# A change to a kernel

A Trainium2 kernel in raw Bass. Each change is traced through the code before it is run; then its result is given, and at the end why.

## The inputs

The reference program's inputs, by name, type and shape:

~~~text
L0_attn_x: float32 [16, 256, 128]
L0_attn_W_qkv: float32 [384, 128]
L0_attn_W_out: float32 [128, 128]
L0_ffn_centroids: float32 [16, 128]
L0_ffn_expert_biases: float32 [16]
L0_ffn_Wr: float32 [16, 128, 128]
L0_ffn_br: float32 [16, 128]
L0_ffn_Ws: float32 [2, 128, 128]
L0_ffn_bs: float32 [2, 128]
L1_attn_ln_gamma: float32 [128]
L1_attn_ln_beta: float32 [128]
L1_attn_w_qkv: float32 [128, 3072]
L1_attn_w_out: float32 [1024, 128]
L1_ffn_w1_w: float32 [512, 128]
L1_ffn_w1_s: float32 [512]
L1_ffn_w2_w: float32 [512, 128]
L1_ffn_w2_s: float32 [512]
L1_ffn_h1_w: float32 [512, 512]
L1_ffn_h1_s: float32 [512]
L1_ffn_h2_w: float32 [512, 512]
L1_ffn_h2_s: float32 [512]
L1_ffn_w3_w: float32 [128, 512]
L1_ffn_w3_s: float32 [128]
~~~

## The kernel

This version passes the check below. Parts that the changes do not touch are left out, as marked.

~~~python
import concourse.bass as bass
from concourse import mybir
from contextlib import ExitStack
def block_kernel(nc, x, w, const, out):
    F32 = mybir.dt.float32
    F32R = mybir.dt.float32r
    U32 = mybir.dt.uint32
    ALU = mybir.AluOpType
    ACT = mybir.ActivationFunctionType
    AX = mybir.AxisListType
    P = 128
    SEQS, LEN, E = x.shape
# ... lines 13 to 28 left out
    CHUNKS = 4
# ... lines 30 to 32 left out
    with ctx:
# ... lines 34 to 154 left out
        bank = [ctx.enter_context(nc.psum_tensor(f"bank{b}", [P, BLK], F32)) for b in range(8)]
# ... lines 156 to 186 left out
        def i_is(i, *ns):
            return isinstance(i, int) and i in ns
# ... lines 189 to 478 left out
        z_chain, z_stats, z_ve, z_rstd, z_xn, z_tp, z_xnT = (
            sem(n) for n in ("z_chain", "z_stats", "z_ve", "z_rstd", "z_xn", "z_tp", "z_xnT"))
# ... lines 481 to 490 left out
        EARLY_CHUNKS = 2
        FIRST_TURNS = 2 * CHUNKS - EARLY_CHUNKS
        def first_normed(c, k):
            if c < EARLY_CHUNKS:
                return zxn[:, c, k, :]
            return xg[:, 2 * (c - EARLY_CHUNKS) + k // 4, k % 4 * P:(k % 4 + 1) * P]
        def first_apply_vector(dve, c):
            dve.wait_ge(z_rstd, c + 1)
            for k in range(CHUNK):
                ins = nc.vector.tensor_scalar(first_normed(c, k), X[:, c * CHUNK + k, :],
                                              zmv[:, c % 2, k, 0:1], zrstd[:, c % 2, k:k + 1],
                                              ALU.subtract, ALU.mult)
            ins.then_inc(z_xn, 1)
# ... lines 504 to 516 left out
        def first_turn_scalar(act, c):
# ... lines 518 to 520 left out
            ins.then_inc(z_xnT, 1)
        def late_turn_tensor(pe, c, half):
            pe.wait_ge(z_xn, c + 1)
            pe.wait_ge(z_xnT, EARLY_CHUNKS + 2 * (c - EARLY_CHUNKS) + half)
            for k in range(4 * half, 4 * half + 4):
                ins = nc.tensor.transpose(Y[:, k % 4 * P:(k % 4 + 1) * P], first_normed(c, k), ident[:, :])
            ins.then_inc(z_tp, 1)
        def late_turn_scalar(act, c, half):
            act.wait_ge(z_tp, EARLY_CHUNKS + 2 * (c - EARLY_CHUNKS) + half + 1)
            nc.scalar.activation(XnT[:, (2 * c + half) * BLK:(2 * c + half + 1) * BLK], Y[:, :], ACT.Copy)\
                .then_inc(z_xnT, 1)
# ... lines 532 to 1024 left out
        def _(sp):
# ... lines 1026 to 1038 left out
            for c in range(EARLY_CHUNKS, CHUNKS):
# ... lines 1040 to 1064 left out
        def _(pool):
# ... lines 1066 to 1068 left out
            for c in range(EARLY_CHUNKS):
                first_rstd_pool(pool, c)
            pool.wait_ge(z_xnT, 1)
            pool_xT(pool, LA, 0, 0)
            pool_xT(pool, LA, 1, 1)
            first_rstd_pool(pool, EARLY_CHUNKS)
            def la_step(i, p):
# ... lines 1076 to 1078 left out
                if i_is(i, 0):
                    first_rstd_pool(pool, EARLY_CHUNKS + 1)
                if i_is(i, 2):
                    pool.wait_ge(z_xnT, FIRST_TURNS)
# ... lines 1083 to 1131 left out
                if kind == "v":
                    continue
                sa_rope_pool(pool, 0, 0, a, kind)
                if (a, kind) in SA_FIRST_ROUNDS:
                    norm_pool(pool, 2, SEQS - 1, SA_FIRST_ROUNDS.index((a, kind)))
            def sa_step(i, p):
                more = not (i_is(i, SEQS - 1))
                for a in range(QUADS):
                    two = behind(i, 2)
                    if a == 0 and two is not None:
                        rstd_pool(pool, 3, two, 0)
                    if a == 1 and two is not None:
                        residual_pool(pool, 3, two)
                    if a == 2 and two is not None:
                        rstd_pool(pool, 3, two, 1)
                    if a == SA_INPUT_SLOT and not i_is(i, SEQS - 2, SEQS - 1):
                        sa_input_pool(pool, i + 2, p)
                    if i_is(i, SEQS - 1):
                        if a == 0:
                            pool.wait_ge(s_w[FFN], 16 * 7)
                            pool.wait_ge(c_junit, SEQS * UNITS_S)
                            pool.wait_ge(c_exp, QUAD * QUADS * (SEQS - 1))
                        ffn_weights_pool(pool, WEIGHT_SLOTS[a][:1])
                    sa_norm_pool(pool, i, a, 0)
                    if i_is(i, SEQS - 1):
                        ffn_weights_pool(pool, WEIGHT_SLOTS[a][1:])
                    if more:
                        sa_rope_pool(pool, i + 1, 1 - p, a, "q")
                    if more:
                        sa_rope_pool(pool, i + 1, 1 - p, a, "k")
            over_sequences(pool, sa_step, 4)
            for i in (SEQS - 2, SEQS - 1):
                for k in range(ROUNDS[3]):
                    norm_pool(pool, 3, i, k)
            def ffn_step(i, p):
                if not (i_is(i, 0)):
                    norm_pool(pool, 4, i - 1, 0)
            over_sequences(pool, ffn_step)
            norm_pool(pool, 4, SEQS - 1, 0)
        @block.vector
        def _(dve):
            chains = [Chain(dve, v_chain[r], n) for r, n in enumerate(
                (norm_marks(0), norm_marks(1), norm_marks(2), norm_marks(3), norm_marks(4)))]
            def run_piece(r, pieces, k, i, p):
                ch = chains[r]
                if k == 0:
                    ch.begin(i)
                ch.i = i
                pieces[k](i, p)
                if k == len(pieces) - 1:
                    ch.end()
            nc.vector.memset(va.rearrange("p a t c -> p (a t c)"), 0.0).then_inc(s_va, 1)
            nc.vector.memset(state.rearrange("p h c -> p (h c)"), 0.0).then_inc(s_va, 1)
            dve.wait_ge(s_va, 2)
            nc.vector.memset(va.rearrange("p a t (h c) -> p (a t h) c", c=HW)[:, :, LA_D:VA], 1.0).then_inc(s_va, 1)
            for c in range(EARLY_CHUNKS):
                first_stats_vector(dve, c)
            for c in range(EARLY_CHUNKS):
                first_apply_vector(dve, c)
            first_stats_vector(dve, EARLY_CHUNKS)
            dve.wait_ge(s_const, 16 * 7)
            for part in range(2):
                la_feat_vector(dve, 0, 0, part)
            n1 = norm_vector(dve, 1, chains[1], lambda p: Yt)
            def la_step(i, p):
                more, live = not i_is(i, SEQS - 1, SEQS), not i_is(i, SEQS)
                if not i_is(i, 0):
                    la_state_vector(dve, i - 1)
                if more:
                    la_feat_vector(dve, i + 1, 1 - p, 0)
                if not i_is(i, 0):
                    la_divide_vector(dve, i - 1, 0)
                if i_is(i, 0):
                    first_apply_vector(dve, EARLY_CHUNKS)
                if not i_is(i, 0, 1, 2):
                    run_piece(1, n1, 3, i - LA_TURN_LAG, 1 - p)
                if live:
                    for g in range(1, LA_GROUPS):
                        la_mask_vector(dve, i, 0, g)
                if more:
# ... lines 1212 to 1217 stand in the diff
                    la_divide_vector(dve, i - 1, 1)
                if not i_is(i, 0, 1):
                    run_piece(1, n1, 1, i - LA_LAG, p)
                if live:
                    for g in range(1, LA_GROUPS):
# ... lines 1223 to 1230 stand in the diff
                if i_is(i, 3):
                    dve.wait_ge(s_wsh, 1)
                    dve.wait_ge(s_ident, 16)
                    nc.vector.scalar_tensor_tensor(Wsh[:, :], Wsh[:, :], 0.5, ident[:, :], ALU.mult, ALU.add)\
                        .then_inc(s_wsh, 1)
            over_sequences(dve, la_step, 4)
            rch = Chain(dve, b_rch, MOE_ROUTER_MARKS)
            rch.begin(0)
            dve.wait_ge(s_gp, 2)
            for part in range(MOE_EXP_PART):
                moe_router_vector(dve, rch, 0, 0, part)
            la_state_vector(dve, SEQS - 1)
            la_divide_vector(dve, SEQS - 1, 0)
            run_piece(1, n1, 3, SEQS - 3, 1)
            for part in range(MOE_EXP_PART, MOE_ROUTER_PARTS):
                moe_router_vector(dve, rch, 0, 0, part)
            rch.end()
            run_piece(1, n1, 0, SEQS - 2, 0)
            la_divide_vector(dve, SEQS - 1, 1)
            run_piece(1, n1, 1, SEQS - 2, 0)
            moe_low_vector(dve, 0, 0)
            moe_scaled_vector(dve, 0, 0)
            moe_scaled_vector(dve, 0, 1)
            run_piece(1, n1, 2, SEQS - 2, 0)
            moe_scaled_vector(dve, 0, 2)
            run_piece(1, n1, 3, SEQS - 2, 0)
            rch.begin(1)
            for part in range(MOE_EXP_PART):
                moe_router_vector(dve, rch, 1, 1, part)
            n2 = norm_vector(dve, 2, chains[2], moe_y, XPAIRS, fine=True)
            def moe_step(i, p):
                for what, part in MOE_ORDER:
                    if what == "norm":
                        if not i_is(i, 0):
                            if i_is(i, 1) and part == len(n2) - 1:
                                dve.wait_ge(n_tp[1], SEQS)
                            run_piece(2, n2, part, i - 1, 1 - p)
                        elif part in MOE_LAST_NORM:
                            run_piece(1, n1, MOE_LAST_NORM.index(part), SEQS - 1, 1)
                    if what == "early" and not i_is(i, SEQS - 2, SEQS - 1):
                        if part == 0:
                            rch.begin(i + 2)
                        rch.i = i + 2
                        moe_router_vector(dve, rch, i + 2, p, part)
                    if what == "late" and not i_is(i, SEQS - 1):
                        rch.i = i + 1
                        moe_router_vector(dve, rch, i + 1, 1 - p, part)
                    if what == "pair":
                        moe_scaled_vector(dve, i, part)
                    if what == "low" and not i_is(i, SEQS - 1):
                        moe_low_vector(dve, i + 1, 1 - p)
                    if what == "next" and not i_is(i, SEQS - 1):
                        moe_scaled_vector(dve, i + 1, part)
            over_sequences(dve, moe_step)
            for a, kind in FIRST_UNITS:
                if kind == "v":
                    continue
                for part in range(2):
                    sa_rope_vector(dve, 0, a, kind, first_bank(a, kind), part)
                if (a, kind) in SA_FIRST_PIECES:
                    k = SA_FIRST_PIECES.index((a, kind))
                    for piece in ((k // 2 * 3, k // 2 * 3 + 1) if k % 2 == 0 else (k // 2 * 3 + 2,)):
                        run_piece(2, n2, piece, SEQS - 1, 1)
            ffn_row_vector(dve)
            ffn_ternary_vector(dve)
            n3 = norm_vector(dve, 3, chains[3], lambda p: ysb, T)
            def sa_step(i, p):
                for a in range(QUADS):
                    last = before(i, p, a)
                    more = not i_is(i, SEQS - 1)
                    for j in range(2):
                        sa_max_vector(dve, i, a, j)
                    if last:
                        for j in range(2, 4):
                            sa_turn_vector(dve, last[0], last[2], j)
                    for j in range(2, 4):
                        sa_max_vector(dve, i, a, j)
                    sa_rec_vector(dve, i, a, 0)
                    if more:
                        for part in range(2):
                            sa_rope_vector(dve, i + 1, a, "q", UB_["q"], part)
                    sa_rec_vector(dve, i, a, 1)
                    if more:
                        for part in range(2):
                            sa_rope_vector(dve, i + 1, a, "k", UB_["k"], part)
                    else:
                        if a == QUADS - 1:
                            ffn_input_vector(dve, 0)
                        ffn_weights_vector(dve, WEIGHT_SLOTS[a])
                    k, back = SA_PIECES[a]
                    of = behind(i, back)
                    if of is not None:
                        run_piece(3, n3, k, of, p if back == 2 else 1 - p)
            over_sequences(dve, sa_step, 4)
            for j in range(2, 4):
                sa_turn_vector(dve, SEQS - 1, QUADS - 1, j)
            nc.vector.tensor_scalar(s1h[:, :], fs[:, 0, :], 0.5, None, ALU.mult).then_inc(s_fs, 1)
            dve.wait_ge(s_fs, 1)
            nc.vector.tensor_tensor(s12[:, :], s1h[:, :], fs[:, 1, :], ALU.mult).then_inc(s_fs, 1)
            dve.wait_ge(s_fs, 2)
            run_piece(3, n3, 1, SEQS - 2, 0)
            ffn_in_vector(dve, 0)
            for k in range(2, len(n3)):
                run_piece(3, n3, k, SEQS - 2, 0)
            for k in range(2):
                run_piece(3, n3, k, SEQS - 1, 1)
            n4 = norm_vector(dve, 4, chains[4], lambda p: yf[:, p, :, :])
            def ffn_step(i, p):
                more, behind = not i_is(i, SEQS - 1), not i_is(i, 0)
                if i_is(i, 0):
                    ffn_input_vector(dve, 1)
                for m in range(2):
                    dve.wait_ge(d_a1, 2 * i + m + 1)
                    if m == 0:
                        dve.wait_ge(d_m2, reached(2 * i))
                    ffn_split_vector(dve, i, m, f1, f1S, d_fhi, d_fs)
                if i_is(i, 0):
                    for k in range(2, len(n3)):
                        run_piece(3, n3, k, SEQS - 1, 1)
                if more:
                    ffn_in_vector(dve, i + 1)
                if behind:
                    ffn_out_vector(dve, i - 1, 1 - p)
                    run_piece(4, n4, 0, i - 1, 1 - p)
                if not i_is(i, SEQS - 2, SEQS - 1):
                    ffn_input_vector(dve, i + 2)
                if behind:
                    run_piece(4, n4, 1, i - 1, 1 - p)
            over_sequences(dve, ffn_step)
            ffn_out_vector(dve, SEQS - 1, 1)
            for k in range(len(n4)):
                run_piece(4, n4, k, SEQS - 1, 1)
        @block.scalar
        def _(act):
            for c in range(EARLY_CHUNKS):
                first_turn_scalar(act, c)
            act.wait_ge(s_va, 3)
            la_exp_scalar(act, 0)
            la_v_scalar(act, 0, 0)
            la_blocks_scalar(act, 0, 0)
            def la_step(i, p):
                more, live = not i_is(i, SEQS - 1, SEQS), not i_is(i, SEQS)
                if more:
                    la_exp_scalar(act, i + 1)
                if live:
                    la_mask_scalar(act, i, 0)
                if more:
# ... lines 1378 to 1385 stand in the diff
                    la_blocks_scalar(act, i + 1, 1 - p)
                if live:
# ... lines 1388 to 1398 stand in the diff
            moe_router_scalar(act, 0, 0)
            la_sums_scalar(act, SEQS - 1, 1)
            norm_scalar(act, 1, SEQS - 3, TB[:, 0:LEN])
            moe_gates_scalar(act, 0, 0)
            la_turn_scalar(act, SEQS - 1)
            norm_scalar(act, 1, SEQS - 2, TB[:, 0:LEN])
            act.wait_ge(s_w[SA], 16 * 4)
            moe_far_scalar(act, 0, FAR)
            moe_router_scalar(act, 1, 1)
            def moe_step(i, p):
                more = not i_is(i, SEQS - 1, SEQS)
                if not i_is(i, 0, 1):
                    norm_scalar(act, 2, i - 2)
                if i_is(i, 1):
                    norm_scalar(act, 1, SEQS - 1)
                if more:
                    moe_gates_scalar(act, i + 1, 1 - p)
                if not i_is(i, SEQS):
                    moe_far_scalar(act, i, 4 + FAR)
                if not i_is(i, SEQS - 2, SEQS - 1, SEQS):
                    moe_router_scalar(act, i + 2, p)
                if more:
                    moe_far_scalar(act, i + 1, FAR)
                if i_is(i, 0, 1, 2):
                    ffn_excess_scalar(act, SEQS - 3 + i, 1 - p)
            over_sequences(act, moe_step, 4)
            moe_step(SEQS, 0)
            for a in range(QUADS):
                sa_v_scalar(act, 0, 0, a, first_bank(a, "v"))
            norm_scalar(act, 2, SEQS - 1)
            def sa_step(i, p):
                for a in range(QUADS):
                    last = before(i, p, a)
                    for j in range(QUAD):
                        sa_exp_scalar(act, i, a, j)
                        if j == 1 and not i_is(i, SEQS - 1):
                            sa_v_scalar(act, i + 1, 1 - p, a, UB_["v"])
                    sa_norm_scalar(act, i, a, 1)
                    if a == SA_NT_SLOT and behind(i, 2) is not None:
                        norm_scalar(act, 3, i - 2, out_bank(i)[:, 0:LEN])
                    for j in range(2, 4):
                        sa_norm_scalar(act, i, a, j)
                    if a in SA_Y_SLOTS and not i_is(i, 0):
                        sa_out_scalar(act, i - 1, SA_Y_SLOTS.index(a), out_bank(i))
                    for j in range(2):
                        sa_turn_scalar(act, i, a, j)
                    if last:
                        sa_pv_scalar(act, *last)
            over_sequences(act, sa_step, 4)
            act.wait_ge(s_fs, 2)
            ffn_in_scalar(act, 0)
            sa_pv_scalar(act, SEQS - 1, 1, QUADS - 1)
            act.wait_ge(c_y, T * SEQS)
            for t in range(T):
                sa_out_scalar(act, SEQS - 1, t, VB[:, t * E:(t + 1) * E])
            def gelu(i, product, dst, written, done):
                for m in range(2):
                    act.wait_ge(written, 2 * i + m + 1)
                    for k in range(2):
                        ob = 2 * m + k
                        ins = nc.scalar.activation(dst[:, ob, :], HB[m][:, k * LEN:(k + 1) * LEN], ACT.Gelu,
                                                   scale=fs[:, 2 + product, ob:ob + 1])
                    ins.then_inc(done, 1)
            def ffn_step(i, p):
                act.wait_ge(d_fs, reached(2 * i))
                gelu(i, 0, f1, d_m1, d_a1)
                if i_is(i, 0):
                    norm_scalar(act, 3, SEQS - 2)
                if not (i_is(i, SEQS - 1)):
                    ffn_in_scalar(act, i + 1)
                if i_is(i, 0):
                    norm_scalar(act, 3, SEQS - 1)
                act.wait_ge(d_y, reached(i))
                gelu(i, 1, f2, d_m2, d_a2)
            over_sequences(act, ffn_step)
        @block.tensor
        def _(pe):
            pe.wait_ge(s_ident, 16)
            for c in range(EARLY_CHUNKS):
                first_turn_tensor(pe, c)
            pe.wait_ge(s_w[LA], 32)
            la_qk_tensor(pe, 0, 0)
            la_v_tensor(pe, 0, 0)
            la_qk_tensor(pe, 1, 1)
            pe.wait_ge(z_xnT, EARLY_CHUNKS)
            def la_step(i, p):
                more, live = not i_is(i, SEQS - 1, SEQS), not i_is(i, SEQS)
                if live:
                    la_scores_tensor(pe, i, p, 0)
                if more:
# ... lines 1489 to 1502 stand in the diff
                    la_scores_tensor(pe, i, p, 1)
                if i_is(i, SEQS - 1):
                    pe.wait_ge(s_w[MOE], 16 * 4)
                    pe.wait_ge(a_feat, SEQS)
                    moe_router_tensor(pe, 0, 0)
# ... lines 1508 to 1520 stand in the diff
            over_sequences(pe, la_step, 4)
            la_sums_tensor(pe, SEQS - 1, 1, 1)
            pe.wait_ge(a_state, SEQS)
            norm_tensor(pe, 1, SEQS - 3, TB)
            la_out_tensor(pe, SEQS - 2)
            la_back_tensor(pe, SEQS - 1, 1)
            moe_gates_tensor(pe, 0, 0)
            pe.wait_ge(n_xnT[1], SEQS - 2)
            la_turn_tensor(pe, SEQS - 1)
            pe.wait_ge(s_wsh, 2)
            pe.wait_ge(s_sel, 1)
            pe.wait_ge(s_brlo, 1)
            for k in range(FAR):
                moe_spread_tensor(pe, 0, 0, k)
            la_out_tensor(pe, SEQS - 1)
            norm_tensor(pe, 1, SEQS - 2, TB)
            pe.wait_ge(n_xnT[1], SEQS - 1)
            moe_spread_tensor(pe, 0, 0, FAR)
            moe_router_tensor(pe, 1, 1)
            def moe_step(i, p):
                more = not i_is(i, SEQS - 1)
                moe_shared_tensor(pe, i, p)
                for k in range(XPAIRS):
                    moe_pair_tensor(pe, i, p, k)
                    if k < 4:
                        moe_spread_tensor(pe, i, p, k + 4)
                    elif more:
                        moe_spread_tensor(pe, i + 1, 1 - p, k - 4)
                    if k == 0 and i_is(i, 1):
                        norm_tensor(pe, 1, SEQS - 1)
                    if k == 0 and not i_is(i, 0, 1):
                        if i_is(i, 2):
                            pe.wait_ge(n_xnT[1], SEQS)
                        norm_tensor(pe, 2, i - 2)
                    if k == 2 and more:
                        moe_gates_tensor(pe, i + 1, 1 - p)
                    if k == 4 and not i_is(i, SEQS - 2, SEQS - 1):
                        moe_router_tensor(pe, i + 2, p)
            over_sequences(pe, moe_step, 4)
            norm_tensor(pe, 2, SEQS - 2)
            pe.wait_ge(c_w, BLOCKS)
            for a, kind in FIRST_UNITS:
                sa_first_wait(pe, a, kind)
                for p in range(2):
                    if first_bank(a, kind) is YB_M[p]:
                        pe.wait_ge(n_yn[2], SEQS - 1 + p)
                sa_unit_tensor(pe, 0, 0, a, kind, first_bank(a, kind))
            norm_tensor(pe, 2, SEQS - 1)
            pe.wait_ge(c_jv, ROPES)
            pe.wait_ge(c_js, VS)
            pe.wait_ge(n_xnT[2], SEQS)
            ffn_count_tensor(pe)
            def sa_step(i, p):
                for a in range(QUADS):
                    n = i * QUADS + a
                    last = before(i, p, a)
                    more = not i_is(i, SEQS - 1)
                    if more or a == 0:
                        sa_scores_tensor(pe, i, p, a)
                    if last:
                        sa_turn_tensor(pe, last[0], last[2], 2)
                        if not more and a - 1 in SA_Y_SLOTS:
                            pe.wait_ge(y_ready[SA], T * (i - 1) + SA_Y_SLOTS.index(a - 1) + 1)
                        sa_turn_tensor(pe, last[0], last[2], 3)
                    if i_is(i, 0) and a == 0:
                        pe.wait_ge(d_ternary, 1)
                    if more:
                        pe.wait_ge(c_pta, reached(2 * n))
                        sa_unit_tensor(pe, i + 1, 1 - p, a, "v", UB_["v"])
                    if last:
                        sa_pv_tensor(pe, *last, 0)
                    if more:
                        pe.wait_ge(c_ptv, reached(2 * (n - 1) + 1))
                        sa_unit_tensor(pe, i + 1, 1 - p, a, "q", UB_["q"])
                        pe.wait_ge(c_ptv, reached(2 * (n - 1) + 2))
                        sa_unit_tensor(pe, i + 1, 1 - p, a, "k", UB_["k"])
                    if last:
                        sa_pv_tensor(pe, *last, 1)
                    if a in SA_Y_SLOTS and not i_is(i, 0):
                        if more:
# ... lines 1601 to 1721 left out
~~~

## The check

Each version is built for the chip and then run in the instruction-level simulator with its race detector on. The run must end, and the outputs must be finite and agree with the reference within bounds. A version can fail by a data race, a semaphore race, a deadlock, NaN or inf, wrong values, a read of memory that it has not written, or a refusal by the build. The simulator fills memory that was never written with NaN and refuses most reads of bytes that still belong to an earlier tile. The race detector takes semaphore waits and drains, with what follows from them, as order. Queue order serves between TensorE's matmuls and transposes, except in the row-tile case below; on another engine it does not order a compute instruction's write after an earlier compute instruction's read, whatever the distance. It also counts as data races, when nothing orders them, two engines on one PSUM bank and 32-partition quadrant, reads included; two matmuls from different row tiles of one tiling mode into one bank and quadrant; and two Pool instructions in which different Q7 cores both read or both write the same 16 partitions, the cores being counted from each operand's start partition. A wait on an engine's compute instruction covers its earlier compute instructions. Most reads of SBUF or PSUM bytes last written under another tensor's name are refused, padding included.

## Change 1, to the kernel above

~~~diff
--- before.py
+++ after.py
@@ -1212,6 +1212,8 @@
                     la_feat_vector(dve, i + 1, 1 - p, 1)
                 if i_is(i, 0):
                     first_stats_vector(dve, EARLY_CHUNKS + 1)
+                if i_is(i, 1):
+                    first_apply_vector(dve, EARLY_CHUNKS + 1)
                 if not i_is(i, 0, 1):
                     run_piece(1, n1, 0, i - LA_LAG, p)
                 if not i_is(i, 0):
@@ -1223,8 +1225,6 @@
                         la_mask_vector(dve, i, 1, g)
                 if not i_is(i, 0, 1):
                     run_piece(1, n1, 2, i - LA_LAG, p)
-                if i_is(i, 0):
-                    first_apply_vector(dve, EARLY_CHUNKS + 1)
                 if i_is(i, 2):
                     dve.wait_ge(s_w[MOE], 16 * 4)
                     nc.vector.tensor_tensor(Wsh[:, :], WsT[:, 0, :], WsT[:, 1, :], ALU.add).then_inc(s_wsh, 1)
@@ -1378,8 +1378,8 @@
                     la_v_scalar(act, i + 1, 1 - p)
                 if not i_is(i, 0):
                     la_sums_scalar(act, i - 1, 1)
-                if i_is(i, 0, 1):
-                    late_turn_scalar(act, EARLY_CHUNKS + i, 0)
+                if i_is(i, 0):
+                    late_turn_scalar(act, EARLY_CHUNKS, 0)
                 if not i_is(i, 0, 1, 2):
                     norm_scalar(act, 1, i - LA_TURN_LAG, TB[:, 0:LEN])
                 if more:
@@ -1388,11 +1388,15 @@
                     la_mask_scalar(act, i, 1)
                 if not i_is(i, 0):
                     la_turn_scalar(act, i - 1)
-                if i_is(i, 0, 1):
-                    late_turn_scalar(act, EARLY_CHUNKS + i, 1)
+                if i_is(i, 0):
+                    late_turn_scalar(act, EARLY_CHUNKS, 1)
+                if i_is(i, 1):
+                    late_turn_scalar(act, EARLY_CHUNKS + 1, 0)
                 if live:
                     la_ktok_scalar(act, i)
                     la_sums_scalar(act, i, 0)
+                if i_is(i, 1):
+                    late_turn_scalar(act, EARLY_CHUNKS + 1, 1)
                 if not i_is(i, 0, 1, 2):
                     ffn_excess_scalar(act, i - LA_LAG - 1, 1 - p)
             over_sequences(act, la_step, 4)
@@ -1489,14 +1493,16 @@
                     la_v_tensor(pe, i + 1, 1 - p)
                 if not i_is(i, 0):
                     la_sums_tensor(pe, i - 1, 1 - p, 1)
+                if i_is(i, 2):
+                    pe.wait_ge(z_xnT, FIRST_TURNS)
                 if not i_is(i, 0, 1):
                     la_out_tensor(pe, i - 2)
                 if not i_is(i, 0, 1, 2):
                     pe.wait_ge(a_va, at_most_all(i + 2))
                     pe.wait_ge(a_state, i)
                     norm_tensor(pe, 1, i - LA_TURN_LAG, TB)
-                if i_is(i, 0, 1):
-                    late_turn_tensor(pe, EARLY_CHUNKS + i, 0)
+                if i_is(i, 0):
+                    late_turn_tensor(pe, EARLY_CHUNKS, 0)
                 if not i_is(i, 0):
                     la_back_tensor(pe, i - 1, 1)
                 if live:
@@ -1508,13 +1514,17 @@
                 if not i_is(i, 0):
                     pe.wait_ge(n_xnT[1], reached(i - LA_TURN_LAG + 1))
                     la_turn_tensor(pe, i - 1)
-                if i_is(i, 0, 1):
-                    late_turn_tensor(pe, EARLY_CHUNKS + i, 1)
+                if i_is(i, 0):
+                    late_turn_tensor(pe, EARLY_CHUNKS, 1)
+                if i_is(i, 1):
+                    late_turn_tensor(pe, EARLY_CHUNKS + 1, 0)
                 if live:
                     la_sums_tensor(pe, i, p, 0)
                     la_ktok_tensor(pe, i, p)
                 if not i_is(i, SEQS - 2, SEQS - 1, SEQS):
                     la_qk_tensor(pe, i + 2, p)
+                if i_is(i, 1):
+                    late_turn_tensor(pe, EARLY_CHUNKS + 1, 1)
                 if live:
                     la_state_tensor(pe, i, p)
                     la_back_tensor(pe, i, 0)
~~~

### Trace

1. The diff, in order.
- Vector, `la_step`: `first_apply_vector(dve, 3)` leaves the tail of i=0 and enters i=1, after `la_feat_vector(..., 1)` and before `la_divide_vector(0, 1)`. It touches xg slots 2 and 3, zmv and zrstd slot 1, X tiles 24 to 31, and z_xn.
- Scalar, first place: `late_turn_scalar` half 0 stays only for chunk 2. It touches Y, XnT and z_xnT.
- Scalar, second place: chunk 2 half 1 stays. Chunk 3 half 0 comes after `la_turn_scalar(0)`, and chunk 3 half 1 after `la_sums_scalar(1, 0)`.
- Tensor, first place: at i=2 a new `pe.wait_ge(z_xnT, FIRST_TURNS)` before `la_out_tensor(0)`. Half 0 stays only for chunk 2.
- Tensor, second place: chunk 3 half 0 comes after `la_turn_tensor(0)`, and chunk 3 half 1 after `la_qk_tensor(3)`, before `la_state_tensor(1)`.

2. Constants. CHUNKS is 4 and EARLY_CHUNKS is 2, so FIRST_TURNS = 2*4 - 2 = 6. The turns index k up to 7, so a chunk has 8 tiles. z_xnT gets 1 for each early chunk (2), then 3 and 4 for chunk 2, and 5 and 6 for chunk 3. The new wait asks for 6, which is exactly the total.

3. Does every late turn still match its count? Tensor waits `EARLY_CHUNKS + 2 * (c - EARLY_CHUNKS) + half`: (2,0) waits 2, (2,1) waits 3, (3,0) waits 4, (3,1) waits 5. Scalar waits one more on z_tp: 3, 4, 5, 6. Both queues keep the order (2,0), (2,1), (3,0), (3,1). Each turn is still called once, so no count is skipped or doubled. XnT blocks are 4, 5, 6 and 7 as before. The printed increments of z_tp's late part come from Tensor only, those of z_xnT from Scalar and those of z_xn from Vector, so the added waits do not admit another engine's increment.

4. Can the apply for chunk 3 read stale statistics? `first_stats_vector(dve, 3)` remains in Vector's i=0. Pool's `first_rstd_pool(pool, EARLY_CHUNKS + 1)` remains in Pool's i=0. The apply begins with `dve.wait_ge(z_rstd, c + 1)`, value 4. Slot 1 of zmv and zrstd was last filled for chunk 3, and there is no chunk 5 to overwrite it. The operands and names are unchanged, so zmv, zrstd and X are written before this read. The wait on Pool's completion closes it.

5. Does Tensor read xg before it is written? (3,0) now stands at i=1 after `la_turn_tensor(pe, 0)` and starts with `pe.wait_ge(z_xn, 4)`. The fourth increment is on the last instruction of the moved apply, and a wait on an instruction covers its earlier ones. Ordered.

6. Deadlock at i=1, Vector against Tensor. Tensor at (3,0) waits for Vector's apply. Before the apply, Vector runs `la_state_vector(0)`, `la_feat_vector(2, ..., 0)`, `la_divide_vector(0, 0)`, the masks (1,0,g) and feature part 1. Their visible Tensor partners stand before (3,0): `la_qk_tensor(2)`, `la_state_tensor(0)` and `la_back_tensor(0, 0)` at i=0, and `la_scores_tensor(1, p, 0)` at the head of i=1. Could `la_turn_tensor(0)` need `la_divide_vector(0, 1)`, which follows the apply? It could, but the apply waits only for Pool's z_rstd of 4, given in Pool's i=0. So the divide is delayed, not blocked. The bodies are left out; on the printed order no cycle forms.

7. Deadlock at i=1, Scalar against Tensor. Scalar runs `la_turn_scalar(0)`, (3,0), ktok(1), sums(1,0), (3,1). Tensor runs turn(0), (3,0), sums(1,0), ktok(1), qk(3), (3,1), state(1), back(1,0). Scalar's (3,0) needs z_tp 5, which Tensor posts before sums. Scalar's ktok and sums need Tensor work that stands before Tensor's (3,1). Tensor's (3,1) needs z_xnT 5, from Scalar's (3,0), which comes earlier still. Scalar's (3,1) needs z_tp 6. Each edge points backwards in these orders.

8. The Y bank between halves. (3,1) overwrites Y after (3,0), while Scalar reads it. `pe.wait_ge(z_xnT, 5)` orders the write after that read. The Trainium skill's PSUM page says that two engines on one bank and quadrant collide even on reads. That requires the read to be complete, and the increment on the activation gives exactly that.

9. Who touches Y next? The old order put Scalar's (3,1) before `la_ktok_scalar(1)`, so a Tensor wait on the ktok copy would have covered it. Now (3,1) is after both ktok(1) and sums(1,0), and that cover is lost. Does `la_out_tensor(0)` then overwrite Y while Scalar still reads? Norm 1 reads Yt, whose name suggests the same bank. The new wait for 6 stands directly before `la_out_tensor(pe, i - 2)` at its first call, i=2, and 6 is posted by the last read of Y.

10. Does something else use Y between (3,0) and that wait? The calls are sums(1,0), ktok(1), qk(3), state(1), back(1,0), then scores(2,0), v(3) and sums(1,1). Their banks are in left-out lines. Nothing printed places one of them in Y, so this stays open but unsupported.

11. Deadlock at the new wait. At i=2 Tensor stops until Scalar's (3,1). Of Tensor's work, Scalar needs before that turn only what stands up to z_tp 6 in i=1, which is already issued. Pool also waits for 6 at i=2, and Scalar's i=1 needs nothing printed from Pool's i=2. The wait is satisfiable.

12. Are the late XnT blocks there when consumed? Gelu reads `HB[m][:, k * LEN:(k + 1) * LEN]` for two k; if HB[m] is one bank, LEN is at most 256. Then a chunk of 8 tiles covers at least 4 sequences, and chunk 3 starts at sequence 12 or later. At i=1 `la_qk_tensor(3)` uses sequence 3, whose XnT columns lie in chunk 0, and `la_v_tensor(3)` at i=2 too. Later reads stand behind the wait for 6. Even with LEN of 512, sequence 3 would lie in chunk 1, one of the early chunks.

13. Was another order carried by the moved waits? (3,0)'s z_xn wait used to sit before `la_back_tensor(0, 1)` and thereby covered Vector's i=0 masks. From i=2 on, `la_back_tensor(i - 1, 1)` has no such turn in front, so its order with Vector must come from other waits. The same holds for Scalar's removed z_tp wait before its next evacuations. Reuse of xg by Pool stays behind `pool.wait_ge(z_xnT, FIRST_TURNS)`; any DMA reuse is in left-out lines.

14. Weighing. No certain fault was found: the counts agree, the orders are acyclic, and the values are unchanged. The riskiest new access is Scalar's late read of Y against `la_out_tensor(0)`, closed by `pe.wait_ge(z_xnT, FIRST_TURNS)`. The residue is a hidden second user of Y or a hidden order that hung on the moved waits, which would show as a data race. The forecast is a pass.

Verdict before the run: it passes the check (chance of passing: 82 in 100).

### Result

The version passed the check.

## Why change 1 passed

A near version failed with a data race:

~~~text
PsumBankConflict: PSUM bank conflict (core 0): PE WRITE(bank0) and the earlier Activation READ(bank0) both use PSUM bank 0, partitions 0-31, and nothing orders them: the earlier instruction is Activation instruction #36 and engine PE is only synchronized with Activation instructions through #35.
Prior Instruction I-4537 : ACT Activation wait:S[z_tp]>=6 out=[dt.float32@XnT_set+3584:[[4096, 128], [1, 512]]] in=[dt.float32@bank0_set:[[512, 128], [1, 512]], 0, 1, 0] func=ActivationFunctionType.Copy  update:S[z_xnT]++1
[cut]
~~~

From that version to this one:

~~~diff
--- before.py
+++ after.py
@@ -1494,4 +1494,6 @@
                 if not i_is(i, 0):
                     la_sums_tensor(pe, i - 1, 1 - p, 1)
+                if i_is(i, 2):
+                    pe.wait_ge(z_xnT, FIRST_TURNS)
                 if not i_is(i, 0, 1):
                     la_out_tensor(pe, i - 2)
~~~

The exposed place is Y, which the near version's message calls bank 0. The change moves Scalar's chunk 3 half 1 turn behind `la_ktok_scalar(act, i)` and `la_sums_scalar(act, i, 0)`. Before, Scalar read Y ahead of both, so a later Tensor wait on either would have covered the read; that cover is likely, since those bodies are left out.

The added `pe.wait_ge(z_xnT, FIRST_TURNS)` at i=2 replaces it. FIRST_TURNS is 2 * 4 - 2 = 6, and the sixth z_xnT increment sits on that last read of Y, so Tensor passes only after it has completed.

The near version differs by this wait alone. Its message shows the Activation instruction that waits for `S[z_tp]>=6`, reads bank0 and updates `S[z_xnT]++1`, with the output at XnT offset 3584 = 7 * 512, the last half chunk. It is Activation instruction #36, while PE was synchronized only through #35. The writing PE instruction is cut from the message; `la_out_tensor(pe, 0)`, directly after the wait, is likely. The deciding rule, two engines on one PSUM bank and quadrant unordered, is in the check, in the message and on the Trainium skill's PSUM page.

On a chip. No chip run of this version is shown, and a pass in the simulator leaves that open.

The trace in hindsight. The forecast was right. Step 9 decided it: the turn's move behind ktok and sums loses an indirect cover, and the wait for 6 restores it; step 11 shows that wait can be met. Steps 6, 7, 9, 10, 12 and 13 lean on left-out bodies, and step 9 takes the bank of `la_out_tensor` from the name Yt. The pass settles for the simulator the doubts of steps 10 and 13: no second user of Y and no lost order showed up there.

To carry over. When a PSUM read is moved later on its engine's queue, past instructions whose completion another engine waits for, check that the next writer of that bank is still ordered behind the moved read, for example by a wait on its own increment or on that of a later compute instruction of its engine.
